# A change to a kernel

A Trainium2 kernel in raw Bass for eight cores. Each change is traced through the code before it is run; then its result is given, and at the end why.

## The inputs

From the reference program:

~~~python
kernel_name = 'mk_hybrid_d1_jaxref_1024_1b0abb'
~~~

The reference program's inputs, by name, type and shape, before any split over the cores:

~~~text
L0_attn_a_x: float32 [8, 2048, 1024]
L0_attn_a_Wq: float32 [1024, 1024]
L0_attn_a_Wk: float32 [1024, 1024]
L0_attn_a_Wv: float32 [1024, 1024]
L0_attn_a_Wo: float32 [1024, 1024]
L0_attn_a_bo: float32 [1024]
L0_attn_a_lambda_q1: float32 [64]
L0_attn_a_lambda_k1: float32 [64]
L0_attn_a_lambda_q2: float32 [64]
L0_attn_a_lambda_k2: float32 [64]
L0_attn_a_delta_gain: float32 [8]
L0_attn_a_cos_head_delta: float32 [8]
L0_attn_a_cos_logit_scale_raw: float32 []
L0_attn_a_subln_weight: float32 [128]
L0_attn_b_W_qkv: float32 [1024, 3072]
L0_attn_b_W_o: float32 [1024, 1024]
L0_ffn_kernel: float32 [1024, 1024]
L0_ffn_bias: float32 [1024]
L0_ffn_a: float32 [1024, 16]
L0_ffn_b: float32 [16, 1024]
~~~

## The kernel

This version passes the check below. Parts that the changes do not touch are left out, as marked.

~~~python
import contextlib
import math
import numpy as np
import concourse.bass as bass
import concourse.mybir as mybir
from concourse.bass_utils import run_bass_kernel_spmd
F32 = mybir.dt.float32
BF16 = mybir.dt.bfloat16
AX = mybir.AxisListType.X
OP = mybir.AluOpType
AF = mybir.ActivationFunctionType
N_CORES = 8
T = 2048
D = 1024
NCH = 8
QT = 512
NQT = T // QT
HA = 8
HB = 16
LAMBDA_INIT = 0.5
COS_MAX = 15.0
ALPHA = 0.5
RMS_EPS = 1e-5
LN_EPS = 1e-5
COS_EPS = 1e-6
EXPB_SHIFT = -4.0
MAGIC = 12582912.0
QA = 256
NKS = 8
E_RING = 4
G_RING = 3
S_RING = 3
EB_RING = 4
QB_RING = 3
T1_RING = (4, 3)
T2_RING = (2, 1)
VA = 129
VB = 65
NTB = T // 128
NUA = NQT * 2 * HA
NSA = NUA * NKS
def ap_of(t, offset, dims):
    return bass.AP(t.tensor if isinstance(t, bass.AP) else t, offset, dims)
def cols_bc(ap, n):
    return bass.AP(ap.tensor, ap.offset, [list(ap.ap[0]), list(ap.ap[1]), [0, n]])
def rows_bc(ap, n):
    return bass.AP(ap.tensor, ap.offset, [list(ap.ap[0]), [0, n], list(ap.ap[1])])
def col_bc(ap, n):
    return bass.AP(ap.tensor, ap.offset, [list(ap.ap[0]), [0, n]])
def every(ap, first, pitch, n):
    return bass.AP(ap.tensor, ap.offset + first, [list(ap.ap[0]), [pitch, n]])
def rows_of(dram, b, n=128):
    return ap_of(dram, b * n * D, [[D, n], [1, D]])
def blocks_of(ap, n):
    return bass.AP(ap.tensor, ap.offset, [list(ap.ap[0]), [128, n], [1, 128]])
def w_cols(dram, c0, n):
    return ap_of(dram, c0, [[D, 128], [128 * D, NCH], [1, n]])
def split(ap, n):
    m = ap.ap[1][1] // n
    return bass.AP(ap.tensor, ap.offset, [list(ap.ap[0]), [m, n], [1, m]])
def flat(ap):
    return bass.AP(ap.tensor, ap.offset, [list(ap.ap[0]), [1, ap.ap[1][1] * ap.ap[2][1]]])
def pair_of(ap):
    return bass.AP(ap.tensor, ap.offset, [list(ap.ap[0]), [VA, 2], [1, 128]])
def ring(n, i):
    return i % n, 16 * (i // n + 1)
# ... lines 67 to 70 left out
    def qk(kind, t, h):
        nonlocal g
        seq.append(("grp", kind, g, t, h, len(norms)))
        late.append(len(norms))
        norms.append((kind, g, t, h))
        g += 1
        if len(late) > 1:
            seq.append(("norm", late.pop(0)))
    def v(t, hf, tb):
        nonlocal g
        seq.append(("grp", "v", g, t, hf, tb))
        while late:
            seq.append(("norm", late.pop(0)))
        seq.append(("vout", g, t, hf, tb))
        g += 1
# ... lines 86 to 95 left out
        def next_v():
            t, hf, tb = todo.pop(0)
            v(t, hf, tb)
            if pair == 0 and hf == 1 and tb == 3:
                seq.extend(("dturn", 8 + 4 * t + i, g - 1) for i in range(4))
            if pair == 1:
                seq.append(("quant",))
# ... lines 103 to 125 left out
    return seq, norms, g
class Pace:
    def __init__(self):
        self.gens, self.calls, self.clock, self.credit, self.out = [], [], 0, 0.0, []
        self.n_ln = NTB
        self.group_bank, self.n_lora = [], 0
        self.banks = []
        self.turned, self.kept = set(), set()
        self.ln_at, self.f_at, self.l_at = {}, {}, {}
        self.made = set()
        self.o_at = {}
        self.turn_steps = 1
    def put(self, *label):
        self.out.append(label)
    def later(self, steps, fn):
        self.calls.append((self.clock + steps, fn))
    def step(self, rate, cap):
        self.clock += 1
        due = [c for c in self.calls if c[0] <= self.clock]
        self.calls = [c for c in self.calls if c[0] > self.clock]
        for _, fn in due:
            fn()
        self.credit = min(self.credit + rate, cap)
        while self.gens and self.credit > 0:
            cost = next(self.gens[0], None)
            if cost is None:
                self.gens.pop(0)
                return
            self.credit -= abs(cost)
            if cost <= 0:
                return
    def take_bank(self):
        name, before = self.banks.pop(0)
        j = len(self.group_bank)
        self.group_bank.append((name, before))
        self.banks.append((name, j))
        return j
    def out_proj(self, b, bias):
        for hf in range(2):
            j = self.take_bank()
            for c in range(NCH):
                if bias:
                    self.o_at[b] = j
                self.put("o_mm", b, hf, c, j)
                if c < NCH - 1 or bias:
                    yield 1
            if bias:
                self.put("o_bias", b, hf, j)
            self.put_later(1, "o_add", b, hf, j)
            self.put_later(2, "o_stat", b, hf, j)
            yield -1
            yield 0
    def put_later(self, steps, *label):
        self.later(steps, lambda: self.put(*label))
    def norm_later(self, b, second, then):
        self.later(3, lambda: self.layer_norm(b, second, then))
    def layer_norm(self, b, second, then):
        i = self.n_ln
        self.n_ln += 1
        self.ln_at[b, second] = i
        self.put("ln_ag", b, i)
        def scale():
            self.put("ln_sc", b, i)
            self.later(4, apply)
        def apply():
            self.put("ln_ap", b, i, second)
            then(i)
        self.later(1, scale)
    def turn_ln(self, b, i):
        self.put("ln_turn", b, i)
        self.later(self.turn_steps, lambda: self.turned.add((b, i)))
    def ffn(self, b, second, stat):
        stage = second[0]
        while (b, self.ln_at.get((b, second))) not in self.turned:
            yield 0
        j = self.take_bank()
        self.l_at[stage, b] = (self.n_lora, j)
        self.n_lora += 1
        for c in range(NCH):
            self.put("l_mm", b, c, j)
            if c < NCH - 1:
                yield 0.3
        self.put_later(1, "l_cp", b, j)
        yield -0.3
        yield 0
        for hf in range(2):
            j = self.take_bank()
            self.f_at[stage, b, hf] = j
            for c in range(NCH):
                self.put("f_mm", b, hf, c, j)
                yield 1
            self.put("f_end", b, hf, j)
            self.put_later(1, "f_add", b, hf, j)
            if stat:
                self.put_later(2, "f_stat", b, hf, j)
            yield -1
            yield 0
    def quant(self, pieces):
        for _ in range(pieces):
            self.put("quant")
            yield 0
    def prepare(self, pieces):
        for _ in range(pieces):
            self.put("prep")
            yield 0
    def after_a(self, n):
        last = n == NTB // 2 - 1
        two = (2 * n, 2 * n + 1)
        if not last:
            self.put("xload", 2 * n + 2)
            self.put("xload", 2 * n + 3)
        for b in two:
            yield from self.out_proj(b, True)
            self.norm_later(b, "a2", lambda i, b=b: self.turn_ln(b, i))
        if last:
            self.put("wq_load", len(self.group_bank) - 1)
        if two[1] == 11:
            self.put("wk_load", len(self.group_bank) - 1)
        for b in two:
            yield from self.ffn(b, "a2", True)
            self.put_later(2, "x2_st", b)
            self.norm_later(b, "a3", lambda i, b=b: self.keep(b, i))
    def keep(self, b, i):
        self.put("xn3_st" if b // 4 == 2 else "xs_turn", b, i)
        self.kept.add(b)
    def project(self, groups, first):
        for g in range(first, first + len(groups)):
            for c in range(NCH):
                self.put("p_mm", g, c)
                yield 1
                if c == 2 and g > first + 1:
                    self.close(g - 2, groups, first)
            self.put("p_ev", g)
            if groups[g - first][0] == "v":
                self.made.add(groups[g - first])
        for g in (g - 1, g):
            yield 0
            yield 0
            self.close(g, groups, first)
        yield 0
        for b in range(4):
            self.put("xload", b)
    def close(self, g, groups, first):
        e = groups[g - first]
        self.put("p_end", g)
        self.made.add(e)
        if e == ("k", NQT - 1, HA - 1):
            self.put("wo_load", g)
    def after_b(self, t):
        four = range(4 * t, 4 * t + 4)
        for b in four:
            yield from self.out_proj(b, False)
            self.norm_later(b, "b2", lambda i, b=b: self.turn_ln(b, i))
        for b in four:
            yield from self.ffn(b, "b2", False)
            self.put_later(2, "out_st", b)
            if b + 4 < NTB:
                self.put_later(2, "xload", b + 4)
QUANT_PIECES = 71
PREP_PIECES = 34
QUANT_EARLY = 48
def project_order():
    def heads(kind, t):
        return [(kind, t, h) for h in range(HA)]
    def values(t):
        return [("v", t, hf, tb) for hf in range(2) for tb in range(4)]
    ahead = heads("k", 0) + heads("k", 1) + values(0) + heads("q", 0) + heads("q", 1)
    behind = [e for two in zip(values(1), heads("k", 2)) for e in two] + values(2) + heads("q", 2)
    return ahead, behind + heads("k", 3) + values(3) + heads("q", 3)
PACE_A = ((2, 2), (1, 2))
LAST_PAIR = 8
PACE_B = (4.2, 3, 3, 3.4)
def plan_background(blocks):
    p = Pace()
    work = {}
    def step(key, rate, cap):
        p.out = work.setdefault(key, [])
        p.step(rate, cap)
    p.banks = [("pB", None)]
    p.gens = [p.quant(QUANT_PIECES - QUANT_EARLY), p.prepare(PREP_PIECES)]
    for s in range(NSA + NKS):
        step(("a", s), *PACE_A[s % 2])
        u = (s - NKS) // NKS
        if u >= 0 and s % NKS == 6 and u % HA == HA - 1 and u < NUA - 1:
            p.gens.append(p.after_a(u // HA))
    ahead, behind = project_order()
    p.banks.insert(0, ("pBc", "tanh"))
    p.turn_steps = 7
    for g in range(len(ahead)):
        if g == LAST_PAIR:
            p.gens.append(p.after_a(NTB // 2 - 1))
        step(("k", g), 6, 6)
    n = 0
    while p.gens or p.calls:
        step(("end_k", n), 1e9, 1e9)
        n += 1
    p.n_groups_a = len(p.group_bank)
    p.credit = 0.0
    p.banks = [("pBb", "proj"), ("pBc", "proj")]
    p.gens = [p.project(behind, len(ahead))]
    p.made.update(ahead)
    nb = len(blocks)
    for s in range(nb + 5):
        if s >= 2 and s - 2 < nb:
            t, c, j = blocks[s - 2]
            if j == 4 * t + 3 and c == HB // 2 - 1:
                p.gens.append(p.after_b(t))
        rate = PACE_B[blocks[min(s, nb - 1) if s >= 0 else 0][0]]
        step(("b", s), rate, rate)
        if s + 2 < nb:
            t, c, j = blocks[s + 2]
            while t and not p.made.issuperset([("q", t, c)] + [("v", t, c // 4, tb) for tb in range(4)]):
                step(("b", s), 8, 8)
    for k in range(4):
        p.banks.insert(0, (f"pS{k}", "exp"))
    n = 0
    while p.gens or p.calls:
        step(("end_b", n), 1e9, 1e9)
        n += 1
    return p, work
def build_program():
    nc = bass.Bass("TRN2", target_bir_lowering=False)
    base = contextlib.ExitStack()
    base.__enter__()
    di = {}
    def dram_in(name, shape):
        di[name] = nc.dram_tensor(name, list(shape), F32, kind="ExternalInput").ap()
    dram_in("xN", (T, D))
    for w in ("WqT", "WkT", "WvT", "WoT", "WqB", "WkB", "WvB", "WoB", "fker"):
# ... lines 355 to 369 left out
    d_out = nc.dram_tensor("out", [T, D], F32, kind="ExternalOutput").ap()
    d_x2t = nc.dram_tensor("x2", [T, D], F32, kind="Internal").ap()
    d_xn3 = nc.dram_tensor("xn3", [T, D], BF16, kind="Internal").ap()
    d_amax = nc.dram_tensor("amax", [128], F32, kind="Internal").ap()
    def sem(name):
        return base.enter_context(nc.semaphore(name))
    def sems(name, n):
        return [sem(f"{name}{i}") for i in range(n)]
    def sb(name, shape, dtype, stack=None):
        return (stack or base).enter_context(nc.sbuf_tensor(name, list(shape), dtype))
    def ps(name, stack, cols=QT):
        return stack.enter_context(nc.psum_tensor(name, [128, cols], F32))
    K = sb("K", (128, HA, T), BF16)
    V = sb("V", (128, 16, HB * VB), BF16)
    Q = sb("Q", (128, HA, T), BF16)
# ... lines 385 to 397 left out
    st = sb("st", (128, NTB, 18), F32)
# ... lines 399 to 422 left out
    E = [sb(f"E{i}", (128, 2, 2, QA), BF16, s2a) for i in range(E_RING)]
# ... lines 424 to 445 left out
    pS = [base.enter_context(nc.psum_tensor(f"pS{i}", [128, 2, QT], F32)) for i in range(2)]
# ... lines 447 to 457 left out
    def late_v(first):
        return ap_of(Vf, 8 * HB * VB // 2 + first, [list(Vf.ap[0]), [1, QT]])
    def q_tile(t):
        return Q[:, :, QT * t:QT * (t + 1)]
    EB = [xn[1][:, 2 * i:2 * i + 2, :] for i in range(EB_RING)]
# ... lines 463 to 472 left out
    def t1_of(n, t):
        return split(early[n % 4] if t < 2 else late_ro[n % 3], 2)
    def t2_of(n, t):
        return Kf[:, 4 + 2 * (n % 2):6 + 2 * (n % 2), QT:QT + QT // 2] if t < 2 else split(late_ro[3], 2)
    def heads_of_v(b, pitch, n, h0, nh):
        ap = V[:, b, :]
        return bass.AP(ap.tensor, ap.offset + pitch * h0, [list(ap.ap[0]), [pitch, nh], [1, n]])
    seq1, norms, n_grp1 = order_one()
    blocks = [(t, c, j) for t in range(NQT) for c in range(HB // 2) for j in range(4 * t + 4)]
    NB = len(blocks)
# ... lines 483 to 493 left out
    def turned(g):
        n = qk_no[groups2[g]]
        return pYb[n % 2][:, :] if g < len(ahead) else qp[n % QB_RING][:, :]
    def bank2(g):
        if g < len(ahead):
            return bank_of[f"pS{g % 4}"]
        return (pBb, pBc)[g % 2][:, :]
    def qa_unit(u):
        t, qs, h = u // (2 * HA), u // HA % 2, u % HA
        return h, slice(QT * t + QA * qs, QT * t + QA * (qs + 1))
    def on_pe(s):
        return s % 2 == 1
    def q_lo(t, j):
        return max(0, 128 * j - QT * t)
    def ln_rows(second, b):
        if second == "a2":
            return xm[b % 2]
        if second == "a3":
            return xm[2 + b % 2]
        return xb2[b % 4]
    d_x, d_w = sems("d_x", 4), sems("d_w", 6)
    d_c, d_sc, d_fa, d_fk, d_am = (sem(n) for n in ("d_c", "d_sc", "d_fa", "d_fk", "d_am"))
    d_nid, d_tri, d_wo = sem("d_nid"), sem("d_tri"), sem("d_wo")
    d_t1, d_yn, d_xt, d_x3 = sems("d_t1", 4), sems("d_yn", 4), sems("d_xt", 4), sems("d_x3", 4)
    d_x2, d_xs, d_yb, d_xb, d_out_s = (sems(n, 4) for n in ("d_x2", "d_xs", "d_yb", "d_xb", "d_out"))
    consts, ln_ag, ln_rs, ln_ap = (sem(n) for n in ("consts", "ln_ag", "ln_rs", "ln_ap"))
# ... lines 520 to 531 left out
    def qp_landed(n):
        return 64 * len(range(n, n_pm - 1, -QB_RING))
    vone, wo_po = sem("vone"), sem("wo_po")
    b_s, b_e, b_m, b_y, b_n, b_yt = (sem(n) for n in ("b_s", "b_e", "b_m", "b_y", "b_n", "b_yt"))
    def x_landed(b, stage):
        return 16 * (b // 4 + 1) + {"one": 0, "a": 64, "b": 128}[stage]
    def tensor_program(pe):
        def wait_turned(t):
            if t < 2:
                pe.wait_ge(t_act, 4 * t + 4)
                pe.wait_ge(t_ve, 4 * t + 4)
            else:
                for i in range(4):
                    pe.wait_ge(d_t1[i], 16 * (t - 1))
# ... lines 546 to 548 left out
        for e in seq1:
            if e[0] == "turn":
                b = e[1]
                pe.wait_ge(ln_ap, b + 1)
                for k in range(2):
                    if b:
# ... lines 555 to 586 left out
        def background(label):
# ... lines 588 to 596 left out
            def wait_bank():
                if before == "tanh":
                    pe.wait_ge(s_g, NSA)
                elif before == "exp":
                    pe.wait_ge(b_e, NB)
                elif before == "proj":
                    pe.wait_ge(p_ev, len(groups2))
                elif before is not None:
                    pe.wait_ge(bg_ev, before + 1)
# ... lines 606 to 628 left out
            elif kind == "o_bias":
                _, b, hf, _ = label
                if b == 0 and hf == 0:
                    pe.wait_ge(z_po, 1)
                    pe.wait_ge(d_fk, 160)
                pe.matmul(bank, sel[:, :], fbb[:, 512 * hf:512 * (hf + 1)], start=False,
                          stop=True).then_inc(bg_mm, 1)
            elif kind == "l_mm":
                _, b, c, _ = label
                if c == 0:
# ... lines 639 to 642 left out
                    else:
                        pe.wait_ge(d_xt[b % 4], 16 * (b // 4 + 1))
                    wait_bank()
                m = pe.matmul(bank[0:16, 0:128], fab[:, c, :], xnT[:, c, 128 * (b % 4):128 * (b % 4 + 1)],
# ... lines 647 to 676 left out
        def step_a(s):
            pe.wait_ge(s_g, s + 1)
            pe.matmul(pL[2 * (s % 2) + 1][:, :], nident[:, :], Gt[s % G_RING][:, :], start=False,
                      stop=True, skip_group_check=True).then_inc(s_a, 1)
        def step_d(s):
            u = s // NKS
            h, _ = qa_unit(u)
            if s:
                pe.wait_ge(s_g, s)
            if s % NKS == 0:
                pe.wait_ge(qn, u + 1)
            for jj in range(2):
                j = 2 * (s % NKS) + jj
                m = pe.matmul(pD[:, QA * jj:QA * (jj + 1)], K[:, h, 128 * j:128 * (j + 1)],
                              Qn[u % 2], start=True, stop=True)
            m.then_inc(s_d, 1)
# ... lines 693 to 731 left out
        def project(g, c0, c1):
            e = groups2[g]
            kind, t = e[0], e[1]
            if c0 == 0:
                if g < 4:
                    pe.wait_ge(s_e, NSA)
                elif g < len(ahead):
                    pe.wait_ge(p_ev, g - 3)
                elif g < len(ahead) + 2:
                    pe.wait_ge(bg_ev, pace.n_groups_a)
                else:
                    pe.wait_ge(p_ev, g - 1)
                if kind == "k":
                    pe.wait_ge(d_w[2 + e[2] // 4], 32)
                elif kind == "q":
                    pe.wait_ge(d_w[e[2] // 4], 32)
                else:
                    pe.wait_ge(d_w[4 + e[2]], 32)
                for i in range(4):
                    if t == 2:
                        pe.wait_ge(d_xs[i], 16)
                    else:
                        pe.wait_ge(d_x3[i], 16 * (t + 1))
            for c in range(c0, c1):
                if kind == "v":
                    lhs, rhs = (xs[t][:, c, 128 * e[3]:128 * (e[3] + 1)],
                                wvb[:, c, 512 * e[2]:512 * (e[2] + 1)])
                elif kind == "k":
                    h = e[2]
                    lhs, rhs = wk2[h // 4][:, c, 128 * (h % 4):128 * (h % 4 + 1)], xs[t][:, c, :]
                else:
                    lhs, rhs = Wo[:, c, 128 * e[2]:128 * (e[2] + 1)], xs[t][:, c, :]
                m = pe.matmul(bank2(g), lhs, rhs, start=c == 0, stop=c == NCH - 1)
            if c1 == NCH:
                m.then_inc(g3, 1)
# ... lines 767 to 843 left out
    def vector_program(ve):
        own = [0]
        def mark(inst):
            inst.then_inc(v_own, 1)
            own[0] += 1
# ... lines 849 to 854 left out
        def ln_stats(b, hf):
            mark(ve.bn_stats(st[:, b, 6 * hf:6 * hf + 6], x[:, b % 4, 512 * hf:512 * (hf + 1)]))
        def ln_aggr(b):
            ve.wait_ge(v_own, own[0])
            ve.bn_aggr(st[:, b, 12:14], st[:, b, 0:12]).then_inc(ln_ag, 1)
        def quantize():
            for _ in range(8):
                yield
            for hf in range(2):
                ve.wait_ge(d_fk, 16 * (hf + 1))
                for i in range(4):
                    m = ve.reduce_max(am[:, 4 * hf + i:4 * hf + i + 1], x[:, i, :], AX,
# ... lines 867 to 886 left out
            for hf in (1, 0):
                if hf == 0:
                    for _ in range(10):
                        yield
                    ve.wait_ge(d_fk, 48)
                for i in range(4):
                    mark(ve.tensor_scalar(x[:, i, :], x[:, i, :], qscale[:, 1:2], MAGIC, OP.mult, OP.add))
# ... lines 894 to 899 left out
                    ve.wait_ge(d_t1[b % 4], 16 * ((b - 8) // 4 + 1))
                    ve.tensor_scalar(wq[:, 4 * hf + i, :], x[:, i, :], -8.0, None, OP.max).then_inc(qz, 1)
                    yield
        quant = quantize()
        def scalars():
# ... lines 905 to 916 left out
            ve.tensor_scalar(sc[:, 280:288], sc[:, 256:264], sc[:, 272:273], None,
                             OP.subtract).then_inc(sc_v, 1)
            ve.wait_ge(sc_a, 1)
            mark(ve.scalar_tensor_tensor(lam[:, :], sc[:, 290:291], LAMBDA_INIT, sc[:, 291:292], OP.add,
# ... lines 921 to 932 left out
        for e in seq1:
# ... lines 934 to 939 left out
            elif e[0] == "apply":
                b = e[1]
                ve.wait_ge(ln_rs, b + 1)
                if b >= 8:
                    ve.wait_ge(t_act, b - 7)
                    ve.wait_ge(t_ve, b - 7)
                ve.tensor_scalar(wq[:, b % 8, :], x[:, b % 4, :], st[:, b, 12:13], st[:, b, 14:15],
                                 OP.subtract, OP.mult).then_inc(ln_ap, 1)
            elif e[0] == "turn":
                b = e[1]
# ... lines 950 to 956 left out
            elif e[0] == "norm":
# ... lines 958 to 961 left out
                ve.scalar_tensor_tensor(dst[:, h, QT * t:QT * (t + 1)], rn[n % 2][:, :], cap,
                                        pqk[g % 4][:, :], OP.min, OP.mult).then_inc(evac, 1)
            elif e[0] == "vout":
                _, g, t, hf, tb = e
# ... lines 966 to 968 left out
        def prepare():
            for hf in range(2):
                for _ in range(8):
                    yield
                ve.wait_ge(d_fk, 64 + 16 * hf)
                for i in range(4):
                    ve.tensor_scalar(Wo[:, 4 * hf + i, :], x[:, i, :], wsc[:, 0:1], None,
                                     OP.mult).then_inc(wo_v, 1)
                    yield
            for _ in range(5):
                yield
            ve.wait_ge(d_fk, 144)
            ve.wait_ge(z_po, 1)
            ve.tensor_scalar(fbb[0:16, :], x[0:16, 0, :], qscale[0:16, 1:2], None, OP.mult)
            yield
            ve.tensor_scalar(fbb[32:33, :], x[32:33, 0, :], qscale[32:33, 1:2], None, OP.mult)
            mark(ve.tensor_scalar(x[64:65, 0, :], x[64:65, 0, :], qscale[64:65, 1:2], None, OP.mult))
            mark(ve.tensor_copy(fbb[96:97, :], x[96:97, 1, :]))
            yield
            ve.wait_ge(v_own, own[0])
            mark(ve.tensor_copy(fbb[64:65, :], x[64:65, 0, :]))
            mark(ve.tensor_tensor(xn[1][96:97, 0:2, :], x[96:97, 1, :], fbb[96:97, :], OP.subtract))
            yield
            ve.wait_ge(v_own, own[0])
            ve.tensor_tensor(fbb[64:65, :], x[64:65, 0, :], fbb[64:65, :], OP.subtract).then_inc(rows_v, 1)
            yield
            yield
        prep = prepare()
        def background(label):
# ... lines 998 to 1006 left out
            elif kind in ("o_add", "o_stat", "l_cp", "f_add", "f_stat"):
# ... lines 1008 to 1010 left out
                if kind in ("o_add", "f_add"):
                    cols = slice(512 * label[2], 512 * (label[2] + 1))
                    ve.wait_ge(bg_mm, j + 1)
                    if kind == "o_add":
                        if label[2] == 0:
                            ve.wait_ge(d_x[b % 4], x_landed(b, stage))
                        ve.tensor_tensor(x[:, b % 4, cols], bank, x[:, b % 4, cols],
                                         OP.add).then_inc(bg_ev, 1)
                    else:
                        ve.scalar_tensor_tensor(x[:, b % 4, cols], bank, qscale[:, 0:1],
                                                x[:, b % 4, cols], OP.mult, OP.add).then_inc(bg_ev, 1)
                elif kind == "l_cp":
                    k, _ = l_at[stage, b]
                    ve.wait_ge(bg_mm, j + 1)
                    ve.tensor_copy(lora[k % 2][0:16, :], bank[0:16, 0:128]).then_inc(bg_ev, 1)
                else:
                    ve.wait_ge(bg_ev, j + 1)
                    ln_stats(b, label[2])
            elif kind == "ln_ag":
                ln_aggr(label[1])
            elif kind == "ln_ap":
                _, b, i, second = label
                ve.wait_ge(ln_rs, i + 1)
                if second == "a2":
                    if b < 2:
                        ve.wait_ge(d_fk, 160)
                    else:
                        ve.wait_ge(d_xt[(b - 2) % 4], 16 * ((b - 2) // 4 + 1))
                elif second == "a3":
                    if b < 2:
                        ve.wait_ge(d_fk, 160)
                    else:
                        ve.wait_ge(d_x3[(b - 2) % 4], 16 * ((b - 2) // 4 + 1))
                elif b >= 4:
                    ve.wait_ge(d_xb[b % 4], 16 * (b // 4))
                else:
                    ve.wait_ge(g3, len(groups2))
                ve.tensor_scalar(ln_rows(second, b), x[:, b % 4, :], st[:, b, 12:13], st[:, b, 15:16],
                                 OP.subtract, OP.mult).then_inc(ln_ap, 1)
        def step_s(s):
            ve.wait_ge(s_l, s + 1)
            ve.wait_ge(s_g, s + 1)
            if s >= S_RING:
                ve.wait_ge(s_e, s - S_RING + 1)
            sx, gt = Sx[s % S_RING], Gt[s % G_RING]
            m = ve.tensor_tensor(sx[:, 0, :], pL[2 * (s % 2)][:, :], gt[:, :], OP.add)
            if not on_pe(s):
                m = ve.tensor_tensor(sx[:, 1, :], pL[2 * (s % 2) + 1][:, :], gt[:, :], OP.subtract)
            m.then_inc(s_s, 1)
        def y_out(u, sg):
            if sg == 0:
                ve.wait_ge(s_y, NKS * (u + 1))
                if u >= 2:
                    ve.wait_ge(yt_po, u - 1)
            ve.tensor_copy(Yt[u % 2][:, sg, :], pY[sg][:, 0:2 * VA]).then_inc(yev, 1)
        def y_rms(u):
            ve.wait_ge(zz_po, u + 1)
            ve.reduce_sum(cu[u % 2][:, 6:8], zz[:, :, :], AX).then_inc(rms_v, 1)
# ... lines 1069 to 1083 left out
        def project(g):
            e = groups2[g]
            t = e[1]
            if e[0] == "v":
                ve.wait_ge(g3, g + 1)
                if t == 2 and e[2:] == (0, 0):
                    ve.wait_ge(vone, 2)
                ve.tensor_copy(heads_of_v(4 * t + e[3], VB, 64, 8 * e[2], 8),
                               split(bank2(g), 8)).then_inc(p_ev, 1)
                return
            n = qk_no[e]
            ve.wait_ge(qb_a, n + 1)
            ring_t1 = T1_RING[t // 2]
            if n >= ring_t1:
                ve.wait_ge(ro_po, n - ring_t1 + 1)
            if t >= 2:
                for i in (2, 3):
                    ve.wait_ge(d_x2[i], 64)
            ve.wait_ge(d_cs[t], 32)
            ve.tensor_tensor(t1_of(n, t), split(bank2(g), 2), split(cosb[t], 2), OP.mult).then_inc(p_ev, 1)
# ... lines 1104 to 1131 left out
        def mask(s):
            t, c, j = blocks[s]
            q0 = q_lo(t, j)
            e = EB[s % EB_RING]
            ve.wait_ge(b_e, s + 1)
            ve.tensor_tensor(e[:, :, q0:q0 + 128], e[:, :, q0:q0 + 128], rows_bc(tri[:, :], 2),
                             OP.mult).then_inc(b_m, 1)
        def norm_b(i, s):
            ve.wait_ge(b_y, s + 1)
            if i >= 3:
                ve.wait_ge(d_yb[(i - 3) % 4], 16 * ((i - 3) // 4 + 1))
            for k in range(2):
                y = pYb[k][:, 0:4 * VB]
                mark(ve.reciprocal(rb[i % 2][:, 4 * k:4 * k + 4], every(y, 64, VB, 4)))
                ve.wait_ge(v_own, own[0])
                ve.tensor_tensor(split(flat(ytb[i % 3][:, 2 * k:2 * k + 2, :]), 4),
                                 bass.AP(y.tensor, y.offset, [list(y.ap[0]), [VB, 4], [1, 64]]),
                                 cols_bc(rb[i % 2][:, 4 * k:4 * k + 4], 64), OP.mult).then_inc(b_n, 1)
# ... lines 1150 to 1161 left out
    def scalar_program(ac):
        ac.wait_ge(consts, 1)
        ac.preload_act_table_set("natural_log_exp_and_others")
        for e in seq1:
# ... lines 1166 to 1170 left out
            elif e[0] == "scalars":
# ... lines 1172 to 1174 left out
                ac.activation(sc[:, 300:308], sc[:, 280:288], AF.Tanh)
                ac.activation(sc[:, 308:309], sc[:, 264:265], AF.Exp, scale=-1.0).then_inc(sc_a, 1)
                ac.wait_ge(sc_v, 2)
                ac.preload_act_table_set("natural_log_exp_and_others")
                ac.activation(lnc[:, :], cvec[:, :], AF.Ln, bias=lntiny).then_inc(lnc_a, 1)
                ac.wait_ge(lnc_a, 1)
            elif e[0] == "grp" and e[1] != "v":
# ... lines 1182 to 1186 left out
            elif e[0] == "norm":
# ... lines 1188 to 1190 left out
                if n >= 2:
                    ac.wait_ge(evac, norms[n - 2][1] + 1)
                ac.activation(rn[n % 2][:, :], pss[n % 2][:, :], AF.Ln, bias=lntiny).then_inc(lnd, 1)
                ac.wait_ge(lnd, n + 1)
                if kind == "q":
                    ac.activation(rn[n % 2][:, :], rn[n % 2][:, :], AF.Exp, scale=-0.5,
                                  bias=lnc[:, h:h + 1]).then_inc(rs, 1)
                else:
                    ac.activation(rn[n % 2][:, :], rn[n % 2][:, :], AF.Exp, scale=-0.5).then_inc(rs, 1)
        ac.wait_ge(evac, n_grp1)
        ac.preload_act_table_set("exp_and_others")
# ... lines 1202 to 1223 left out
        def project(g):
            e = groups2[g]
            if e[0] == "v":
                return
            n = qk_no[e]
            ac.wait_ge(g3, g + 1)
            if n >= QB_RING:
                if n - QB_RING < n_pm:
                    ac.wait_ge(pm3, n - QB_RING + 1)
                else:
                    ac.wait_ge(d_qp[n % QB_RING], qp_landed(n - QB_RING))
            ac.activation(qb[n % QB_RING][:, :], bank2(g), AF.Copy).then_inc(qb_a, 1)
# ... lines 1236 to 1238 left out
        for label in work.get(("b", -2), ()) + work.get(("b", -1), ()):
            if label[0] == "p_ev":
                project(label[1])
        for s in range(NB):
# ... lines 1243 to 1247 left out
            else:
                ac.wait_ge((d_xt, d_x3)[s // 2][2 + s % 2], 64)
            ac.activation(EB[s % EB_RING][:, :, q0:QT], pS[s % 2][:, :, q0:QT], AF.Exp, scale=0.125,
                          bias=EXPB_SHIFT).then_inc(b_e, 1)
            for label in work.get(("b", s), ()):
                if label[0] == "p_ev":
                    project(label[1])
    def gpsimd_program(po):
        own = [0]
        def done(inst):
            inst.then_inc(p_own, 1)
            own[0] += 1
            po.wait_ge(p_own, own[0])
        po.dma_start(out=blk[:, :], in_=di["blk"]).then_inc(d_c, 16)
        po.dma_start(out=ident[:, :], in_=di["ident"]).then_inc(d_c, 16)
# ... lines 1263 to 1266 left out
        po.dma_start(out=fab[:, :, :], in_=ap_of(di["fa"], 0, [[16, 128], [2048, NCH], [1, 16]])
                     ).then_inc(d_fa, 16)
        po.dma_start(out=nident[:, :], in_=di["ident"]).then_inc(d_nid, 16)
        po.wait_ge(consts, 1)
        for e in seq1:
            if e[0] == "stats":
                b = e[1]
                po.wait_ge(ln_ag, b + 1)
                done(po.tensor_scalar(st[:, b, 14:15], st[:, b, 13:14], LN_EPS, None, OP.add))
                po.tensor_tensor(st[:, b, 14:15], st[:, b, 14:15], mhalf, OP.pow).then_inc(ln_rs, 1)
        in_b = [0]
        def make_qn(u):
            h, qsl = qa_unit(u)
            if u >= 2:
                po.wait_ge(s_d, NKS * (u - 1))
            po.tensor_tensor(Qn[u % 2], Q[:, h, qsl], col_bc(gs[:, h:h + 1], QA),
                             OP.mult).then_inc(qn, 1)
# ... lines 1284 to 1298 left out
        def y_rms(u):
            c = cu[u % 2]
            po.wait_ge(rms_v, u + 1)
            done(po.tensor_tensor(c[:, 6:8], c[:, 6:8], c[:, 4:6], OP.add))
            done(po.tensor_tensor(c[:, 8:10], c[:, 6:8], col_bc(mhalf, 2), OP.pow))
            if u >= 3:
                k, v = ring(4, u - 3)
                po.wait_ge(d_yn[k], v)
            po.tensor_tensor(yt[u % 3][:, :, :], z[:, :, :], cols_bc(c[:, 8:10], 128),
                             OP.mult).then_inc(yt_po, 1)
        def background(label):
            kind = label[0]
            if kind == "ln_sc":
                _, b, i = label
                po.wait_ge(ln_ag, i + 1)
                done(po.tensor_scalar(st[:, b, 14:15], st[:, b, 13:14], LN_EPS, None, OP.add))
                po.tensor_tensor(st[:, b, 15:16], st[:, b, 14:15], mhalf, OP.pow).then_inc(ln_rs, 1)
            elif kind == "wk_load":
                po.wait_ge(bg_mm, label[1] + 1)
                po.dma_start(out=q_tile(2), in_=w_cols(di["WkB"], 512, 512)).then_inc(d_w[3], 16)
            elif kind == "wo_load":
                po.wait_ge(g3, k3_last + 1)
                for hf in range(2):
                    po.dma_start(out=wo2[hf], in_=w_cols(di["WoB"], 512 * hf, 512)).then_inc(d_wo, 16)
            elif kind == "p_end":
                add(label[1])
            elif kind == "wq_load":
                po.wait_ge(bg_mm, label[1] + 1)
                for hf in range(2):
                    po.dma_start(out=Wo[:, :, 512 * hf:512 * (hf + 1)],
# ... lines 1329 to 1337 left out
        po.dma_start(out=wkb0[:, :, :], in_=w_cols(di["WkB"], 0, 512)).then_inc(d_w[2], 16)
        for s in range(-3, NSA + NKS):
# ... lines 1340 to 1356 left out
            if s >= 0 and k == 5 and s // NKS + 2 < NUA:
                make_qn(s // NKS + 2)
        def add(g):
            e = groups2[g]
            if e[0] == "v":
                return
            kind, t, h = e
            n = qk_no[e]
            if e == ("q", 0, 0):
                for i in range(4):
                    po.wait_ge(d_yn[i], 16 * (NUA // 4))
                po.dma_start(out=tri[:, :], in_=di["tri"]).then_inc(d_tri, 16)
            po.wait_ge(ro_w, n + 1)
            dst = K[:, h, QT * t:QT * (t + 1)] if kind == "k" else Q2[t][:, h, :]
            po.tensor_tensor(split(dst, 2), t1_of(n, t), t2_of(n, t), OP.add).then_inc(ro_po, 1)
            if e == ("q", 1, HA - 1):
                po.wait_ge(ro_po, n + 1)
                po.memset(every(Vb, 8 * HB * VB + 64, VB, 8 * HB), 1.0).then_inc(vone, 1)
# ... lines 1375 to 1391 left out
    def sync_program(sy):
        def load_x(dram, b):
            sy.dma_start(out=x[:, b % 4, :], in_=rows_of(dram, b)).then_inc(d_x[b % 4], 16)
        def bcast(dst, name, n):
            sy.dma_start(out=dst, in_=ap_of(di[name], 0, [[0, 128], [1, n]])).then_inc(d_sc, 16)
# ... lines 1397 to 1406 left out
        def load_fker(hf):
            sy.dma_start(out=x[:, :, :], in_=ap_of(di["fker"], 4 * hf * 128 * D,
                                                   [[D, 128], [128 * D, 4], [1, D]])).then_inc(d_fk, 16)
        def quantize():
            sy.wait_ge(ln_ap, NTB)
            load_fker(0)
            for _ in range(12):
# ... lines 1414 to 1429 left out
        for e in seq1:
            if e[0] == "apply" and e[1] + 4 < NTB:
                sy.wait_ge(ln_ap, e[1] + 1)
                load_x(di["xN"], e[1] + 4)
            elif e[0] == "dturn":
                _, b, g = e
                t, tb = b // 4, b % 4
                k, v = ring(4, b - 8)
                sy.wait_ge(ln_ap, b + 1)
                sy.wait_ge(grp, g + 1)
                if v > 16:
# ... lines 1441 to 1445 left out
        def prepare():
            sy.wait_ge(qz, 8)
            for hf in range(2):
                if hf:
                    sy.wait_ge(wo_v, 4)
                sy.dma_start(out=x[:, :, :], in_=ap_of(di["WoT"], 4 * hf * 128 * D,
                                                       [[D, 128], [128 * D, 4], [1, D]])).then_inc(d_fk, 16)
                for _ in range(12):
                    yield
            sy.wait_ge(wo_v, 8)
            sy.dma_start(out=x[0:16, 0, :], in_=di["fb"]).then_inc(d_fk, 16)
            for r in (32, 64):
                sy.dma_start(out=x[r:r + 1, 0, :], in_=ap_of(di["fbias"], 0, [[D, 1], [1, D]])
                             ).then_inc(d_fk, 16)
            sy.dma_start(out=x[96:97, 1, :], in_=ap_of(di["bo"], 0, [[D, 1], [1, D]])).then_inc(d_fk, 16)
            for _ in range(8):
                yield
            sy.wait_ge(rows_v, 1)
            sy.dma_start(out=fbb[97:98, :], in_=xm[0][96:97, :]).then_inc(d_fk, 16)
            yield
            load_x(di["xN"], 0)
            load_x(di["xN"], 1)
            yield
        prep = prepare()
        in_b = [0]
        def background(label):
# ... lines 1472 to 1476 left out
            elif kind == "xload":
# ... lines 1478 to 1484 left out
                else:
                    if b >= 4:
                        sy.wait_ge(ln_ap, ln_at[b - 4, "a3"] + 1)
                        sy.wait_ge(d_x2[b % 4], 16 * (b // 4))
                    load_x(di["xN"], b)
            elif kind == "ln_turn":
                i = label[2]
                stage = "b" if in_b[0] else "a"
                turns = d_xb if in_b[0] else d_xt
                sy.wait_ge(ln_ap, i + 1)
                if b >= 4:
                    sy.wait_ge(bg_mm, f_at[stage, b - 4, 1] + 1)
# ... lines 1497 to 1505 left out
            elif kind == "xs_turn":
                sy.wait_ge(ln_ap, label[2] + 1)
                sy.wait_ge(bg_mm, o_at[b] + 1)
                sy.wait_ge(bg_mm, f_at["a", b, 1] + 1)
                if b >= 4:
                    sy.wait_ge(d_x3[b % 4], 16 * (b // 4))
                sy.dma_start(out=xs[b // 4][:, :, 128 * (b % 4):128 * (b % 4 + 1)], in_=ln_rows("a3", b),
                             transpose=True).then_inc(d_x3[b % 4], 16)
                sy.wait_ge(d_x2[b % 4], 16 * (b // 4 + 1))
            elif kind == "p_ev":
                swap(label[1])
            elif kind == "xn3_st":
                sy.wait_ge(ln_ap, label[2] + 1)
                if b >= 4:
                    sy.wait_ge(d_x3[b % 4], 16 * (b // 4))
                sy.dma_start(out=rows_of(d_xn3, b), in_=ln_rows("a3", b)).then_inc(d_x3[b % 4], 16)
                sy.wait_ge(d_x2[b % 4], 16 * (b // 4 + 1))
            elif kind == "out_st":
# ... lines 1524 to 1527 left out
        def load_rope(t):
            for dst, name in ((cosb[t], "cosb"), (sinb[t], "sinbs")):
                sy.dma_start(out=dst, in_=ap_of(di[name], QT * t, [[T, 128], [1, QT]])).then_inc(d_cs[t], 16)
# ... lines 1531 to 1548 left out
        def load_xs(i):
            sy.wait_ge(d_x3[i], 48)
            sy.dma_start(out=xs[2][:, :, 128 * i:128 * (i + 1)], in_=rows_of(d_xn3, 8 + i),
                         transpose=True).then_inc(d_xs[i], 16)
        def swap(g):
            e = groups2[g]
            if e[0] == "v":
                return
            n = qk_no[e]
            k = n % QB_RING
            sy.wait_ge(qb_a, n + 1)
            if n - QB_RING >= n_pm:
                sy.wait_ge(ro_w, n - QB_RING + 1)
            for r in range(0, 128, 32):
                sy.dma_start(out=qp[k][r:r + 32, :], in_=qb[k][r ^ 32:(r ^ 32) + 32, :]).then_inc(d_qp[k], 16)
# ... lines 1564 to 1571 left out
        for t in (2, 3):
            sy.wait_ge(ln_ap, ln_at[10 + t, "a3"] + 1)
            sy.wait_ge(d_x2[t - 2], 64)
            load_rope(t)
# ... lines 1576 to 1602 left out
def _host_prep(inputs):
    f = np.float32
    def rows(w):
        return np.ascontiguousarray(w.reshape(NCH, 128, D))
# ... lines 1607 to 1632 left out
    com["cosb"] = np.ascontiguousarray(np.tile(cos_, (4, 1)))
    sin_block = np.concatenate([-sin_, sin_], axis=0)
    com["sinbs"] = np.ascontiguousarray(np.tile(sin_block, (2, 1)))
# ... lines 1636 to 1648 left out
def kernel(**inputs):
    in_maps = _host_prep(inputs)
    nc = build_program()
    res = run_bass_kernel_spmd(nc, in_maps, core_ids=list(range(N_CORES)))
    outs = []
    for i in range(N_CORES):
        o = np.asarray(res.results[i]["out"])
        outs.append(o.reshape(T, D))
    return np.ascontiguousarray(np.stack(outs)).astype(np.float32)
~~~

## The check

Each version is built for the chip and then run in the instruction-level simulator with its race detector on. The run must end, and the outputs must be finite and agree with the reference within bounds. A version can fail by a data race, a semaphore race, a deadlock, NaN or inf, wrong values, a read of memory that it has not written, or a refusal by the build. The simulator fills memory that was never written with NaN and refuses most reads of bytes that still belong to an earlier tile.

## Change 1, to the kernel above

~~~diff
--- before.py
+++ after.py
@@ -1,5 +1,6 @@
 import contextlib
 import math
+from functools import partial
 import numpy as np
 import concourse.bass as bass
 import concourse.mybir as mybir
@@ -135,16 +136,26 @@
         self.made = set()
         self.o_at = {}
         self.turn_steps = 1
+        self.dve, self.room, self.freed, self.gap = [], 0.0, set(), 1
     def put(self, *label):
         self.out.append(label)
     def later(self, steps, fn):
         self.calls.append((self.clock + steps, fn))
-    def step(self, rate, cap):
+    def vector(self, steps, cost, *label, then=None):
+        self.later(steps, lambda: self.dve.append((cost, label, then)))
+    def step(self, rate, cap, room):
         self.clock += 1
         due = [c for c in self.calls if c[0] <= self.clock]
         self.calls = [c for c in self.calls if c[0] > self.clock]
         for _, fn in due:
             fn()
+        self.room = min(self.room + room, max(room, 1.0))
+        while self.dve and self.room > ROOM_LEAST:
+            cost, label, then = self.dve.pop(0)
+            self.room -= cost
+            self.put(*label)
+            if then:
+                then()
         self.credit = min(self.credit + rate, cap)
         while self.gens and self.credit > 0:
             cost = next(self.gens[0], None)
@@ -171,26 +182,31 @@
                     yield 1
             if bias:
                 self.put("o_bias", b, hf, j)
-            self.put_later(1, "o_add", b, hf, j)
-            self.put_later(2, "o_stat", b, hf, j)
+            self.vector(1, 1, "o_add", b, hf, j, then=lambda j=j: self.freed.add(j))
+            self.vector(2, 1, "o_stat", b, hf, j, then=partial(self.stats_put, b, "a2" if bias else "b2", hf))
             yield -1
-            yield 0
+            while j not in self.freed:
+                yield 0
+            yield from [0] * self.gap
     def put_later(self, steps, *label):
         self.later(steps, lambda: self.put(*label))
-    def norm_later(self, b, second, then):
-        self.later(3, lambda: self.layer_norm(b, second, then))
-    def layer_norm(self, b, second, then):
+    def stats_put(self, b, second, hf):
+        if hf == 0:
+            return
         i = self.n_ln
         self.n_ln += 1
         self.ln_at[b, second] = i
-        self.put("ln_ag", b, i)
+        self.vector(0, 0.3, "ln_ag", b, i, then=lambda: self.later(1, scale))
         def scale():
             self.put("ln_sc", b, i)
-            self.later(4, apply)
-        def apply():
-            self.put("ln_ap", b, i, second)
-            then(i)
-        self.later(1, scale)
+            self.vector(4, 1.1, "ln_ap", b, i, second, then=applied)
+        def applied():
+            if second == "a3":
+                self.keep(b, i)
+                if b + 4 < NTB:
+                    self.put("xload", b + 4)
+            else:
+                self.turn_ln(b, i)
     def turn_ln(self, b, i):
         self.put("ln_turn", b, i)
         self.later(self.turn_steps, lambda: self.turned.add((b, i)))
@@ -205,9 +221,11 @@
             self.put("l_mm", b, c, j)
             if c < NCH - 1:
                 yield 0.3
-        self.put_later(1, "l_cp", b, j)
+        self.vector(1, 0.4, "l_cp", b, j, then=lambda: self.freed.add(j))
         yield -0.3
-        yield 0
+        while j not in self.freed:
+            yield 0
+        yield from [0] * self.gap
         for hf in range(2):
             j = self.take_bank()
             self.f_at[stage, b, hf] = j
@@ -215,11 +233,21 @@
                 self.put("f_mm", b, hf, c, j)
                 yield 1
             self.put("f_end", b, hf, j)
-            self.put_later(1, "f_add", b, hf, j)
+            self.vector(1, 1.1, "f_add", b, hf, j, then=lambda j=j, hf=hf: self.added(b, hf, j, stat))
             if stat:
-                self.put_later(2, "f_stat", b, hf, j)
+                self.vector(2, 1, "f_stat", b, hf, j, then=partial(self.stats_put, b, "a3", hf))
             yield -1
-            yield 0
+            while j not in self.freed:
+                yield 0
+            yield from [0] * self.gap
+    def added(self, b, hf, j, stat):
+        self.freed.add(j)
+        if hf and stat:
+            self.put_later(1, "x2_st", b)
+        elif hf:
+            self.put_later(1, "out_st", b)
+            if b + 4 < NTB:
+                self.put_later(1, "xload", b + 4)
     def quant(self, pieces):
         for _ in range(pieces):
             self.put("quant")
@@ -231,20 +259,17 @@
     def after_a(self, n):
         last = n == NTB // 2 - 1
         two = (2 * n, 2 * n + 1)
-        if not last:
-            self.put("xload", 2 * n + 2)
-            self.put("xload", 2 * n + 3)
+        if n == 0:
+            self.put("xload", 2)
+            self.put("xload", 3)
         for b in two:
             yield from self.out_proj(b, True)
-            self.norm_later(b, "a2", lambda i, b=b: self.turn_ln(b, i))
         if last:
             self.put("wq_load", len(self.group_bank) - 1)
         if two[1] == 11:
             self.put("wk_load", len(self.group_bank) - 1)
         for b in two:
             yield from self.ffn(b, "a2", True)
-            self.put_later(2, "x2_st", b)
-            self.norm_later(b, "a3", lambda i, b=b: self.keep(b, i))
     def keep(self, b, i):
         self.put("xn3_st" if b // 4 == 2 else "xs_turn", b, i)
         self.kept.add(b)
@@ -275,12 +300,8 @@
         four = range(4 * t, 4 * t + 4)
         for b in four:
             yield from self.out_proj(b, False)
-            self.norm_later(b, "b2", lambda i, b=b: self.turn_ln(b, i))
         for b in four:
             yield from self.ffn(b, "b2", False)
-            self.put_later(2, "out_st", b)
-            if b + 4 < NTB:
-                self.put_later(2, "xload", b + 4)
 QUANT_PIECES = 71
 PREP_PIECES = 34
 QUANT_EARLY = 48
@@ -293,30 +314,34 @@
     behind = [e for two in zip(values(1), heads("k", 2)) for e in two] + values(2) + heads("q", 2)
     return ahead, behind + heads("k", 3) + values(3) + heads("q", 3)
 PACE_A = ((2, 2), (1, 2))
+ROOM_A = (0.5, -0.5, 1.1, 0.1, 0.5, 0.1, 1.1, 0.1)
+ROOM_LEAST = 0.4
+ANY = 1e9
 LAST_PAIR = 8
 PACE_B = (4.2, 3, 3, 3.4)
 def plan_background(blocks):
     p = Pace()
     work = {}
-    def step(key, rate, cap):
+    def step(key, rate, cap, room=ANY):
         p.out = work.setdefault(key, [])
-        p.step(rate, cap)
+        p.step(rate, cap, room)
     p.banks = [("pB", None)]
     p.gens = [p.quant(QUANT_PIECES - QUANT_EARLY), p.prepare(PREP_PIECES)]
     for s in range(NSA + NKS):
-        step(("a", s), *PACE_A[s % 2])
+        step(("a", s), *PACE_A[s % 2], ROOM_A[s % NKS])
         u = (s - NKS) // NKS
         if u >= 0 and s % NKS == 6 and u % HA == HA - 1 and u < NUA - 1:
             p.gens.append(p.after_a(u // HA))
     ahead, behind = project_order()
     p.banks.insert(0, ("pBc", "tanh"))
     p.turn_steps = 7
+    p.gap = 0
     for g in range(len(ahead)):
         if g == LAST_PAIR:
             p.gens.append(p.after_a(NTB // 2 - 1))
         step(("k", g), 6, 6)
     n = 0
-    while p.gens or p.calls:
+    while p.gens or p.calls or p.dve:
         step(("end_k", n), 1e9, 1e9)
         n += 1
     p.n_groups_a = len(p.group_bank)
@@ -339,7 +364,7 @@
     for k in range(4):
         p.banks.insert(0, (f"pS{k}", "exp"))
     n = 0
-    while p.gens or p.calls:
+    while p.gens or p.calls or p.dve:
         step(("end_b", n), 1e9, 1e9)
         n += 1
     return p, work
~~~

### Trace

1. Hunks in order.
- Import of `partial`; new fields `dve`, `room`, `freed`, `gap` in `Pace`.
- `vector()` appends a DVE label to a FIFO `dve`; `step()` drains it while `room > ROOM_LEAST`, after the due calls and before the generators.
- `out_proj`: `o_add`/`o_stat` go through the FIFO; the next group starts once `j in self.freed`, plus `gap` steps. Touches the background banks, `bg_mm`, `bg_ev`.
- `norm_later`/`layer_norm` become `stats_put`; `ln_ag`, `ln_ap` join the FIFO. Touches `st`, `ln_ag`, `ln_rs`, `ln_ap`, `xm`.
- `applied` issues `keep` and `xload b+4` (x ring, `d_x`).
- `ffn`: `l_cp`, `f_add`, `f_stat` through the FIFO; `added` emits `x2_st`, `out_st`, `xload`.
- `after_a`/`after_b` lose those labels; only `n == 0` loads blocks 2 and 3.
- `plan_background`: `ROOM_A` in stage a, unlimited room elsewhere, `gap = 0` from stage k on; end loops also drain `dve`.
No emitting code for any engine changes; only the placement of labels does.

2. Does `bg_ev` still count groups in order? PE waits `bg_ev, before + 1`, and the adds are `o_add`, `l_cp`, `f_add`, each with `then_inc(bg_ev, 1)`. Each is appended one step after its group ends. Groups end in j order, and `dve` pops from the front, so increment j+1 comes from group j. The stat of hf 0 may sit ahead of a later add, but never reorders adds. Order holds.

3. Closures. `then=lambda: self.freed.add(j)` for `l_cp` binds j late, and `j = self.take_bank()` rebinds it in the hf loop. The generator stays in `while j not in self.freed: yield 0` until that lambda has run, so j is still the LoRA group. The other lambdas take `j=j, hf=hf`. `partial(self.stats_put, b, "a2", hf)` matches `(self, b, second, hf)`. `scale` and `applied` are defined before any deferred call runs.

4. Are LN indices consistent with `ln_ag`, `ln_rs`, `ln_ap`? i is taken when the hf=1 stat is popped. `ln_ag` is appended by `later(0)`, so it runs next step; since `step` drains in FIFO order, i order is kept. `ln_sc` follows one step later on Pool, `ln_ap` at least four steps after that, again FIFO. DVE waits `ln_rs, i + 1`, Pool waits `ln_ag, i + 1`, and counts match from i = NTB = 16. `ln_aggr` still has `ve.wait_ge(v_own, own[0])` after the two `ln_stats`, so `st` is read finished.

5. x ring. Blocks 0 and 1 come from `prepare`, 2 and 3 from `after_a(0)`, 4 to 15 from `applied` with `b + 4 < NTB`: one load per block, so `x_landed(b,"a")` = 16*(b//4+1)+64 still fits. Could `xload 4` overwrite slot 0 while block 0 is read? The handler waits `ln_ap, ln_at[b - 4, "a3"] + 1` and `d_x2[b % 4], 16 * (b // 4)`. The first follows DVE's last read, the second is completion of the store, which the Trainium skill's DMA page counts as landed only at the full 16. `x2_st` is put one step after `f_add`, well before `xs_turn` and `xload` in the sync list. Part of its handler is left out. Closed by the two printed waits.

6. Could `o_add` for b+4 be placed on DVE ahead of the a3 `ln_ap` of b, so that DVE waits for a load that waits for DVE? Blocks b and b+4 are two pairs apart. Between them lies a whole `after_a` of ten groups, each at least one step even at rate 1e9. The chain from `f_stat` to `ln_ap` is about eight steps. In stage b, `out_st` and `xload b+4` follow the last `f_add` of b, while b+4 belongs to the next `after_b`. No cycle.

7. Bank waits between PE and DVE. In stage a there is one bank: if the add is popped at step f, `yield from [0] * 1` returns at f and the next `o_mm` is at f+1, the old distance of one step. In stages k and b `gap` is 0, and group j may start in the very step of add j-1. There two banks rotate, `("pBc","tanh")`,`("pB", …)` then `pBb`,`pBc`, so `before` is j-2. Add j-2 is at c(j-2)+1, and group j starts no earlier than c(j-1)+1 ≥ c(j-2)+2. The awaited increment is in an earlier step. In `end_k`, `f_end` can share a step with `l_cp`; DVE's `l_cp` only needs `bg_mm` of the previous step, and the PE waits alone. No cycle there.

8. Does stage a keep up? Weight loads are gated: PE `project` for "q" (g from 24) waits `d_w[e[2] // 4], 32`, and `wq_load` is emitted after the last pair's `out_proj`. If that label fell after g = 24, PE and the loader would wait for each other. Trace by hand: quant and prep use 23+34 steps, done before s = 70 when `after_a(0)` is appended. Credit 2,1 gives an o group six steps.
Group 1: start 71, ends 76, add at 77, next start 78. Group 2: ends 83, add 84, start 85. Group 3: add 91, start 92. Group 4: ends 97, at 98 room is 0.8, so the add is popped, start 99.
LoRA b0: ends 100, its copy waits behind the stat until 102, start 103. f groups: `ln_ap` goes first at 109, `f_add` at 110; the next add at 117. LoRA b1 starts 118, copy at 122, start 123. f adds at 130 and 137. The generator is popped at 138, next pair starts at 139.

9. That is 68 steps per pair against 64 produced, so lag grows by about 4 per pair. `after_a(5)` starts near 411; its `out_proj` ends near 440, so `wk_load` is well inside stage a (ends at 519). `after_a(6)` starts near 479: four o groups by about 507, then l and about one f before 519. Left for stage k: f, l, f, f, about 9 steps at rate 6. `after_a(7)` then needs about 8 steps for `out_proj`, so `wq_load` lands near k step 17.

10. Correction to the estimate: two borderline room values (0.4 at steps 100 and 120) depend on float rounding and could shift a pair by a step or two, and phases differ per pair. An average near 72 steps per pair would be needed to push `wq_load` past 24. The room budget (3.0 per 8 steps, 24 per 64, against 22.8 per pair) does not force that. The margin of roughly 6 k steps holds on this hand count.

11. Buffers under delay: `xm` rows wait `d_xt`/`d_x3` of b-2; `ln_turn` waits `bg_mm, f_at[stage, b - 4, 1] + 1`; `xs_turn` waits `o_at[b]` and `f_at`; `lora[k % 2]` is rewritten after `bg_mm, j + 1`, which covers f groups of k-2 because the Trainium skill's TensorE page says matmuls start and complete in program order. Late `a3` of blocks 12 and 13 use the same waits as 14 and 15 already did in stage k. `load_rope` waits `ln_at[12/13,"a3"]` and `d_x2`. Later groups on `pBc` are held by `bg_ev, pace.n_groups_a`.

12. Weighing: data races are closed by printed semaphore waits, none of which changed. The riskiest new placement is `wq_load` drifting later within stage k, closed by the count to about step 17 against g = 24; next is `xload b+4`, closed by its `ln_ap` and `d_x2` waits. Remaining doubt is a hidden ordering cycle in left-out background and step code (deadlock). Forecast: the version is expected to pass.

Verdict before the run: it passes the check (chance of passing: 82 in 100).

### Result

The version deadlocked.

~~~text
DeadlockException: Deadlock detected!
simulate(): machine quiescent with 5 timeline(s) still parked — deadlock:
  Core 0: DVE waits for ACT, ACT waits for PE, PE waits for PL, PL waits for DVE.
  Core 0: DVE is stuck at I-21371 (EventSemaphore, just before kernel.py:1128): qb_a (Sem195) is 16 and must be >= 17. ACT I-27120 (Activation, kernel.py:1260) would add 1, but comes 2 instructions after I-27118, where ACT is stuck; 47 more instructions would add to it.
  Core 0: ACT is stuck at I-27118 (EventSemaphore, just before kernel.py:1260): g3 (Sem194) is 24 and must be >= 25. PE I-12023 (Matmult, kernel.py:789) would add 1, but comes 12 instructions after I-12011, where PE is stuck; 71 more instructions would add to it.
  Core 0: PE is stuck at I-12011 (EventSemaphore, just after kernel.py:659): d_w0 (Sem104) is 16 and must be >= 32. PL I-30010 (DMACopy, kernel.py:1353) would add 16, but comes 12 instructions after I-29998, where PL is stuck.
  Core 0: PL is stuck at I-29998 (EventSemaphore, just before kernel.py:1339): ln_ag (Sem155) is 44 and must be >= 45. DVE I-21379 (BNStatsAggregate, kernel.py:884) would add 1, but comes 8 instructions after I-21371, where DVE is stuck; 19 more instructions would add to it.
  Core 0: SP is stuck at I-30667 (EventSemaphore, just after kernel.py:1576): ln_ap (Sem157) is 43 and must be >= 44. DVE I-21377 (TensorScalarPtr, kernel.py:1073) would add 1, but comes 6 instructions after I-21371, where DVE is stuck; 20 more instructions would add to it.
~~~

## Trying a fix

PE waits in `project(24)` for `d_w0` >= 32. Pool's `wq_load` supplies the second 16, but Pool is parked at `ln_sc` 44 (`ln_ag` >= 45). DVE's `ln_ag` 44 lies behind DVE's `project(24)`, which needs `qb_a` 17, hence ACT, hence PE's `g3` 25. Index 44 is 16 + 28, block 14's a2 norm: the last pair's `out_proj` is not yet fully recorded at step 24. Steps 8 to 10 placed `wq_load` near 17. The `freed` waits and `ROOM_A` carry pair 6 into stage k, where `step(("k", g), 6, 6)` spends two steps on each nine-unit group and a2 turns take seven. `wq_load` must precede g = 24, yet stay behind the last reads of `Wo`. Stage k has unlimited room, so catching up there leaves the stage-a pacing alone.

~~~diff
--- before.py
+++ after.py
@@ -340,5 +340,5 @@
         if g == LAST_PAIR:
             p.gens.append(p.after_a(NTB // 2 - 1))
-        step(("k", g), 6, 6)
+        step(("k", g), 9, 9)
     n = 0
     while p.gens or p.calls or p.dve:
~~~

Nine units finish one group per step. The last pair's four projection groups take four steps instead of eight, and block 13's two FFN groups save two more, which puts `wq_load` near step 20. New risk: `f_end` can share a step with `l_cp`, and bank reuse sits one step behind its add. Both should hold, since the projections that DVE needs to reach those labels are ones PE has already issued. Left-out loop order and the end of stage k remain the doubt. Chance of passing: 70 in 100.

The patched version passed the check.

The pass bears out that recording `wq_load` earlier breaks the ring; the patched version was not run on a chip. It does not show step 20, the two steps credited to block 13, or the engines' order in stage k, which the forecast guessed from left-out loops. The patch cures this schedule by placement and gives up spacing between background groups there. Nothing in the plan forces `wq_load` before g = 24; a loop over `step` until it is recorded would.

## Why change 1 failed

In a static plan, the label that feeds a blocking wait, and everything ahead of it in its own in-order stream, must be able to finish without anything that comes behind that wait. Here Pool's `ln_sc` 44, ahead of `wq_load`, needed DVE work that stood behind `project(24)`. Before the change fixed delays held that place; no wait did. A chip would hang: the code's waits cannot be met, the Trainium skill's PSUM page makes the ScalarE, VectorE and GpSimdE queues strict FIFO and keeps matmuls in program order, and its hang page lists unsatisfiable waits as a cause.

The trace in hindsight. Step 8 named the right cycle, `wq_load` after g = 24. Steps 9 and 10 then failed.

Step 9 used 68 steps for every pair, though the second pair starts in another phase of `ROOM_A`. A hand count in exact decimals gives that pair 71 (139 to 210); float rounding where room is 0.4 can shift it by a step or two.

Step 9 also charged stage k only matmul steps. `ffn` waits for `turned`. A norm whose statistics end in stage k needs one step to `ln_ag`, one to `ln_sc`, four to `ln_ap` and seven to `turned`. The run shows `wq_load` recorded too late for g = 24.

Step 10 compared totals only, though `min(self.room + room, max(room, 1.0))` discards room. Step 12 took over the false count of about step 17, and its doubt about unseen code was misplaced.

To carry over. When a change replaces fixed delays in a static plan by a throttled queue, trace at least two periods in their different phases, including the cap that discards budget, and then compare the label that feeds a blocking wait with its consumer's place, adding every latency of the later stage.
